# A change to a kernel

A Trainium2 kernel in Tile. Each change is traced through the code before it is run; then its result is given, and at the end why.

## The inputs

From the reference program:

~~~python
kernel_name = 'mk_macaron_d4_jaxref_r8_82cc13'
~~~

The reference program's inputs, by name, type and shape:

~~~text
L0_attn_x: float32 [2, 512, 256]
L0_attn_q_w: float32 [256, 256]
L0_attn_k_w: float32 [256, 256]
L0_attn_v_w: float32 [256, 256]
L0_attn_g_w: float32 [256, 256]
L0_attn_out_w: float32 [256, 256]
L0_attn_fc1_w: float32 [256, 1024]
L0_attn_fc1_b: float32 [1024]
L0_attn_fc2_w: float32 [1024, 256]
L0_attn_fc2_b: float32 [256]
L0_attn_retn_norm_w: float32 [256]
L0_attn_final_norm_w: float32 [256]
L0_ffn_wg_router: float32 [32, 256]
L0_ffn_w_gate: float32 [32, 256, 176]
L0_ffn_w_up: float32 [32, 256, 176]
L0_ffn_w_down: float32 [32, 176, 256]
L0_ffn_ws_gate: float32 [256, 352]
L0_ffn_ws_up: float32 [256, 352]
L0_ffn_ws_down: float32 [352, 256]
L1_attn_Wq: float32 [256, 256]
L1_attn_bq: float32 [256]
L1_attn_Wk: float32 [256, 256]
L1_attn_bk: float32 [256]
L1_attn_Wv: float32 [256, 256]
L1_attn_bv: float32 [256]
L1_attn_Wo: float32 [256, 256]
L1_attn_bo: float32 [256]
L1_attn_Wi: float32 [256, 1]
L1_attn_bi: float32 [1]
L1_ffn_weight: float32 [256, 256]
L1_ffn_bias: float32 [256]
L2_attn_W_in: float32 [256, 1288]
L2_attn_conv_w: float32 [768, 4]
L2_attn_conv_b: float32 [768]
L2_attn_dt_bias: float32 [8]
L2_attn_A_log: float32 [8]
L2_attn_D_param: float32 [8]
L2_attn_norm_w: float32 [512]
L2_attn_W_out: float32 [512, 256]
L2_ffn_wg: float32 [256, 8]
L2_ffn_W: float32 [8, 256, 256]
L2_ffn_b: float32 [8, 256]
L3_attn_in_proj_w: float32 [256, 8512]
L3_attn_conv_w: float32 [4352, 4]
L3_attn_conv_b: float32 [4352]
L3_attn_dt_bias: float32 [64]
L3_attn_A_log: float32 [64]
L3_attn_D_param: float32 [64]
L3_attn_norm_w: float32 [4096]
L3_attn_out_proj_w: float32 [4096, 256]
L3_ffn_gate_w: float32 [8, 256]
L3_ffn_w1: float32 [8, 256, 176]
L3_ffn_w2: float32 [8, 176, 256]
L3_ffn_w3: float32 [8, 256, 176]
L3_ffn_sw1: float32 [256, 176]
L3_ffn_sw2: float32 [176, 256]
L3_ffn_sw3: float32 [256, 176]
~~~

## The kernel

This version passes the check below. Parts that the changes do not touch are left out, as marked.

~~~python
from contextlib import ExitStack, contextmanager, nullcontext
from itertools import groupby
import numpy as np
import concourse.bass as bass
import concourse.tile as tile
from concourse import mybir
F32 = mybir.dt.float32
AF = mybir.ActivationFunctionType
ALU = mybir.AluOpType
AX = mybir.AxisListType
I32 = mybir.dt.int32
PSUM = bass.MemoryType.PSUM
DRAM = bass.MemoryType.DRAM
P = 128
B, S, D = 2, 512, 256
T = B * S
NC = T // P
CB = S // P
KD = D // P
# ... lines 20 to 57 left out
        rows = [(base[:, None, :] * g[:, :, None]).reshape(S, D) for g in (qf, kf)]
# ... lines 59 to 62 left out
class Net:
    def __init__(self, ctx, tc, a, out):
        self.ctx, self.tc, self.nc, self.a, self.out = ctx, tc, tc.nc, a, out
        self.keep = ctx.enter_context(tc.tile_pool(name="keep", bufs=1))
        self.wpool = ctx.enter_context(tc.tile_pool(name="weights", bufs=5))
# ... lines 68 to 78 left out
        self.ident = self.c["ident"]
        self.ones = self.c["le"][:, P : 2 * P]
        self.eps = self.keep.tile([P, 1], F32, name="eps")
        nc.vector.memset(self.eps, EPS)
    def w(self, name):
        return self.wpool.tile([P, WCOLS], F32, tag="w", name=name)
# ... lines 85 to 92 left out
    def evac(self, out, in_):
        self.turn ^= 1
        if self.turn:
            self.nc.vector.tensor_copy(out, in_)
        else:
            self.nc.scalar.copy(out, in_)
    def rsqrt(self, out, in_, scale=1.0):
        self.nc.scalar.activation(out, in_, AF.Sqrt, bias=self.eps, scale=scale)
        self.nc.vector.reciprocal(out, out)
# ... lines 102 to 104 left out
                ps = psum.tile([P, S], F32, tag="mm", name="ps_tr")
# ... lines 106 to 126 left out
        xT = es.enter_context(self.tc.tile_pool(name="xT", bufs=1)).tile([P, KD, T], F32, name="xT")
        with self.tc.tile_pool(name="ln", bufs=1) as p:
# ... lines 129 to 135 left out
        self.rsqrt(r, r, scale=1.0 / D)
# ... lines 137 to 141 left out
        gt = pool.tile([P, NC, e], F32, name="tk_gt")
# ... lines 143 to 160 left out
        ps = psum.tile([P, NC, e], F32, tag="mm", name="ps_lg")
# ... lines 162 to 173 left out
        ps = psum.tile([P, KD, e], F32, tag="mm", name="ps_rt")
# ... lines 175 to 194 left out
        acc = [psA.tile([P, 2, D], F32, tag="acc", name=f"acc{i}") for i in range(2)]
        def front(gv, uv, bw):
            pg = psM.tile([P, S], F32, tag="mm", name="pg")
            pu = psM.tile([P, S], F32, tag="mm", name="pu")
# ... lines 199 to 227 left out
        ct = pool.tile([8, groups, T], F32, name="combT")
        for g in range(groups):
            for half in range(B):
                ps = psum.tile([8, S], F32, tag="mm", name="ps_ct")
# ... lines 232 to 237 left out
    def slot_lists(self, sb, tp, psM, mask, e, n, cap, r):
# ... lines 239 to 242 left out
        GE = P // HI
        NG = e // GE
        pre = tp.tile([P, NC + 1, e], F32, name="sl_pre")
# ... lines 246 to 248 left out
        pos = psM.tile([P, NC + 1, e], F32, tag="mm", name="ps_pos")
        nc.tensor.matmul(pos, self.ones, pre, start=True, stop=False, skip_group_check=True)
# ... lines 251 to 285 left out
            ps = psM.tile([P, GE, LO], F32, tag="mm", name="ps_sl")
# ... lines 287 to 296 left out
        pt = psM.tile([P, nt], F32, tag="mm", name="ps_slt")
# ... lines 298 to 305 left out
    def experts_sparse(self, ew, ps, xes, table, rows, lists, w, ex, f, tiles, per):
        nc = self.nc
        get, put = lists
        FH = f // 2
# ... lines 310 to 384 left out
        units = [(e, tiles[i : i + 2]) for e in ex for i in range(0, len(tiles), 2)]
        N = len(units)
        st, held = {}, {}
        def fetch(n):
            e, js = units[n]
            if e not in held:
                held[e] = load(e)
            st[n] = [held[e], gather(n, e, js)]
# ... lines 393 to 408 left out
    def moe(self, pre, names, E, F, K, FS, PER, tiles, cap, r, scores, scale):
        nc, tc, a = self.nc, self.tc, self.a
        router, wg, wu, wd, sg, su, sd = (a[pre + n] for n in names)
        RW = D + E
        with ExitStack() as es:
# ... lines 414 to 417 left out
            rows = self.dram.tile([r * T, D], F32, name="rows")
# ... lines 419 to 427 left out
            with ExitStack() as fs:
                psA = fs.enter_context(tc.tile_pool(name="f0a", bufs=2, space=PSUM))
                psM = fs.enter_context(tc.tile_pool(name="f0m", bufs=4, space=PSUM))
                psL = fs.enter_context(tc.tile_pool(name="f0l", bufs=2, space=PSUM))
                xT = fs.enter_context(tc.tile_pool(name="xT", bufs=1)).tile([P, KD, T], F32, name="xT")
                work = fs.enter_context(tc.tile_pool(name="f0w", bufs=2))
                sb = fs.enter_context(tc.tile_pool(name="f0", bufs=1))
                with tc.tile_pool(name="ln", bufs=1) as lp:
# ... lines 436 to 463 left out
            with tc.tile_pool(name="f0y", bufs=3) as yp:
                for c in range(NC):
                    y = yp.tile([P, K, D], F32, tag="y8", name="y8")
                    nc.sync.dma_start(y, rv[c, :, :K, :])
                    xc = self.x[:, c, :]
# ... lines 469 to 492 left out
    def l0_attn(self):
        nc, tc, a = self.nc, self.tc, self.a
        pre = "L0_attn_"
        HQ = 32
        NQ = P // HQ
        NG = NH // NQ
        assert NQ == NG
        with ExitStack() as es:
            sb = es.enter_context(tc.tile_pool(name="a0", bufs=1))
            wk = es.enter_context(tc.tile_pool(name="a0w", bufs=2))
            psS = es.enter_context(tc.tile_pool(name="a0s", bufs=1, space=PSUM))
            psM = es.enter_context(tc.tile_pool(name="a0m", bufs=3, space=PSUM))
# ... lines 505 to 515 left out
            nw, fw = self.col(pre + "retn_norm_w", D), self.col(pre + "final_norm_w", D)
# ... lines 517 to 520 left out
            for i in range(2):
                ts.append(sb.tile([P, 2, NH, HQ], F32, name=f"t{i}"))
                nc.gpsimd.memset(ts[i], 0.0)
            for i in range(4):
                vas.append(sb.tile([P, NH, HQ], F32, name=f"va{i}"))
                nc.gpsimd.memset(vas[i], 0.0)
                nc.gpsimd.memset(vas[i][:, :, DH : DH + 1], 1.0)
            for i in range(3):
                kvs.append(sb.tile([P, NG, P], F32, name=f"kv{i}"))
                nc.gpsimd.memset(kvs[i], 0.0)
            h0 = sb.tile([P, NC, D], F32, name="h0")
# ... lines 532 to 549 left out
            def norm(c):
# ... lines 551 to 557 left out
                pt = psM.tile([P, KD, P], F32, tag="mm", name="pt_h")
# ... lines 559 to 564 left out
            def project(c):
                cc, hT = c % CB, S_[c].pop("hT")
                pq = psM.tile([P, 2 * D], F32, tag="mm", name="pq")
                for k in range(KD):
                    nc.tensor.matmul(pq, hT[:, k, :], w1[:, k, 0:2, :], start=(k == 0), stop=(k == KD - 1))
                pv = psM.tile([P, 2, D], F32, tag="mm", name="pv")
                for k in range(KD):
                    nc.tensor.matmul(pv, hT[:, k, :], w1[:, k, 2:4, :], start=(k == 0), stop=(k == KD - 1))
                raw = wk.tile([P, 2 * D], F32, tag="raw", name="raw")
                nc.scalar.copy(raw, pq)
                t1 = wk.tile([P, 2 * D], F32, tag="t1", name="t1")
                t2 = wk.tile([P, 2 * D], F32, tag="t2", name="t2")
                raw2 = raw.rearrange("p (n two) -> p n two", two=2)
                sn2 = tab[:, cc, 1, :].rearrange("p (n two) -> p n two", two=2)
                t22 = t2.rearrange("p (n two) -> p n two", two=2)
                for i in range(2):
                    nc.gpsimd.tensor_tensor(t22[:, :, i], raw2[:, :, 1 - i], sn2[:, :, i], ALU.mult)
                nc.vector.tensor_tensor(t1, pq, tab[:, cc, 0, :], ALU.mult)
                t = ts[c % 2]
                nc.vector.tensor_tensor(
                    t.rearrange("p s h d -> p (s h) d")[:, :, 0:DH],
                    t1.rearrange("p (h d) -> p h d", d=DH),
                    t2.rearrange("p (h d) -> p h d", d=DH),
                    ALU.add,
                )
                va = vas[c % 4]
                nc.scalar.copy(va[:, :, 0:DH], pv[:, 0, :].rearrange("p (h d) -> p h d", h=NH))
                sg = wk.tile([P, D], F32, tag="sg", name="sg", bufs=5)
                nc.scalar.activation(sg, pv[:, 1, :], AF.Silu)
                S_[c].update(t=t, va=va, sg=sg)
            def turn(c):
                cc, t, va = c % CB, S_[c].pop("t"), S_[c]["va"]
                for n, name in ((1, "kT"), (0, "qT")):
                    pt = psM.tile([P, NG, P], F32, tag="mm", name="pt_" + name)
# ... lines 599 to 606 left out
                    pk = psM.tile([P, NG, P], F32, tag="mm", name="pkv")
# ... lines 608 to 636 left out
            def values(c):
                s = S_[c]
                cc, va, sT, qT = c % CB, s.pop("va"), s.pop("sT"), s.pop("qT")
                po = psS.tile([P, NG, P], F32, tag="o", name="po")
                for g in range(NG):
                    for r in range(NQ):
                        nc.tensor.matmul(
# ... lines 644 to 648 left out
                            skip_group_check=True,
                        )
                if cc > 0:
                    for g in range(NG):
                        nc.tensor.matmul(
# ... lines 654 to 658 left out
                            skip_group_check=True,
# ... lines 660 to 662 left out
            def gate(c):
                s = S_[c]
                oT, sg = s.pop("oT"), s.pop("sg")
                pt = psM.tile([P, NG, P], F32, tag="mm", name="pt_o")
# ... lines 667 to 671 left out
                sq = wk.tile([P, NH, DH], F32, tag="sq", name="sq")
# ... lines 673 to 688 left out
            def turn_back(c):
                od = S_[c].pop("od")
                pt = psM.tile([P, KD, P], F32, tag="mm", name="pt_d")
# ... lines 692 to 695 left out
            ssq = sb.tile([P, NC], F32, name="ssq")
            def out(c):
                odT = S_[c].pop("odT")
                pw = psM.tile([P, D], F32, tag="mm", name="pw")
                for k in range(KD):
                    nc.tensor.matmul(pw, odT[:, k, :], w1[:, k, 4, :], start=(k == 0), stop=(k == KD - 1))
                xc, hc = self.x[:, c, :], h0[:, c, :]
                nc.vector.tensor_tensor(hc, hc, pw, ALU.add)
                sq = wk.tile([P, D], F32, tag="hn", name="hsq")
# ... lines 705 to 708 left out
            def mlp_in(b):
# ... lines 710 to 717 left out
                for k in range(KD):
                    pt = psM.tile([P, CB, P], F32, tag="mm", name="pt_m")
# ... lines 720 to 722 left out
            def mlp_up(b, fs):
                if b not in gTs:
                    gTs[b] = wk.tile([P, NF, S], F32, tag="gT", name="gT", bufs=1)
                for f in fs:
                    pf = psS.tile([P, S], F32, tag=f"s{f % 4}", name="pf")
# ... lines 728 to 732 left out
            def mlp_down(b, cs):
                for cc in cs:
                    c = b * CB + cc
                    py = psS.tile([P, D], F32, tag=f"s{cc % 4}", name="py")
# ... lines 737 to 769 left out
    def l1_weights(self):
        nc, tc = self.nc, self.tc
        with tc.tile_pool(name="f1keep", bufs=1) as keep:
            self.bwT = keep.tile([P, KD, D], F32, name="bwT")
            self.hb = self.row("L1_ffn_bias", pool=keep)
            with tc.tile_pool(name="f1p", bufs=1) as sb, tc.tile_pool(name="f1pm", bufs=2, space=PSUM) as psM:
# ... lines 776 to 787 left out
                    ps = psM.tile([P, D], F32, tag="mm", name="ps_bw")
# ... lines 789 to 793 left out
    def l1_ffn(self):
        nc, tc = self.nc, self.tc
        with ExitStack() as es:
            psM = es.enter_context(tc.tile_pool(name="f1m", bufs=8, space=PSUM))
            xT = self.layernorm_T(es, psM)
            nc.vector.tensor_tensor(self.x, self.x, self.hb.unsqueeze(1).to_broadcast([P, NC, D]), ALU.add)
            for c in range(NC):
                ps = psM.tile([P, D], F32, tag="mm", name="ps_y")
# ... lines 802 to 806 left out
    def l1_attn(self):
        nc, tc, a = self.nc, self.tc, self.a
        pre = "L1_attn_"
# ... lines 810 to 813 left out
        with ExitStack() as es:
            psS = es.enter_context(tc.tile_pool(name="a1s", bufs=1, space=PSUM))
            psM = es.enter_context(tc.tile_pool(name="a1m", bufs=2, space=PSUM))
            sb = es.enter_context(tc.tile_pool(name="a1", bufs=1))
            wt = self.w("w4")[:, : KD * 4 * D].rearrange("p (k n d) -> p k n d", k=KD, n=4)
# ... lines 819 to 824 left out
            before = sb.tile([P, CB, S], F32, name="before")
# ... lines 826 to 830 left out
            xT = sb.tile([P, KD, T], F32, name="xT")
            self.transpose_tokens(xn, xT, psM)
            nc.vector.tensor_tensor(self.x, self.x, bo.unsqueeze(1).to_broadcast([P, NC, D]), ALU.add)
            pi = psM.tile([P, NC], F32, tag="mm", name="pi")
# ... lines 835 to 853 left out
                pb = psM.tile([P, S], F32, tag="mm", name="pb")
# ... lines 855 to 884 left out
                    pq = psM.tile([P, S], F32, tag="mm", name="pq")
# ... lines 886 to 897 left out
            for b in range(B):
                px = psM.tile([P, KD + 1, P], F32, tag="mm", name="px")
# ... lines 900 to 919 left out
                pk = psM.tile([P, KD, P], F32, tag="mm", name="pk")
                for m in range(KD):
                    for k in range(KD):
                        nc.tensor.matmul(
                            pk[:, m, :],
                            wt[:, k, 1, m * P : (m + 1) * P],
# ... lines 926 to 931 left out
                for m in range(KD):
                    nc.vector.scalar_tensor_tensor(kT[:, m, :], pk[:, m, :], bk[:, m : m + 1], used, ALU.add, ALU.mult)
                    nc.gpsimd.tensor_tensor(
                        kb[:, m],
                        kT[:, m, :].unsqueeze(1).to_broadcast([P, GH, P]),
                        self.c["hm"].unsqueeze(2).to_broadcast([P, GH, P]),
                        ALU.mult,
                    )
                km.append(kb)
                pv = psM.tile([P, D], F32, tag="mm", name="pv")
                for k in range(KD):
                    nc.tensor.matmul(pv, xk[:, k, :], wt[:, k, 2, :], start=(k == 0), stop=(k == KD - 1))
# ... lines 944 to 950 left out
                va.append(v)
            Q = 4
            NQ = NH // Q
            units = [(c, q) for c in range(NC) for q in range(NQ)]
            st = {}
            po = {}
            mx = sb.tile([P, NC, NH], F32, name="mx")
            def scores(n):
                c, q = units[n]
                g, h0 = q // 2, (q % 2) * Q
                ps = psS.tile([P, Q, P], F32, name=f"ps_s{n % 2}")
                nc.tensor.matmul(
                    ps, qT[:, g, c * P : (c + 1) * P], km[c // CB][:, g, h0 : h0 + Q, :], start=True, stop=True
                )
                m = mx[:, c, q * Q : (q + 1) * Q]
                nc.vector.tensor_reduce(m, ps, AX.X, ALU.max)
                p = sb.tile([P, Q, P], F32, name=f"p{n % 4}")
                nc.vector.tensor_tensor(p, ps, m.unsqueeze(2).to_broadcast([P, Q, P]), ALU.subtract)
                nc.scalar.activation(p, p, AF.Exp)
                st[n] = p
            def turn(n):
                p = st[n]
                pt = psS.tile([P, Q, P], F32, name=f"ps_t{n % 2}")
                for h in range(Q):
                    nc.tensor.transpose(pt[:, h, :], p[:, h, :], self.ident)
                pT = sb.tile([P, Q, P], F32, name=f"pT{n % 2}")
                nc.scalar.copy(pT, pt)
                st[n] = pT
            def values(n):
                c, q = units[n]
                if q == 0:
                    po[c] = psS.tile([P, NH, DH + 1], F32, name=f"po{c % 2}")
                pT = st.pop(n)
                for h in range(Q):
                    nc.tensor.matmul(
                        po[c][:, q * Q + h, :], pT[:, h, :], va[c // CB][:, q * Q + h, :], start=True, stop=True
                    )
                if q == NQ - 1:
                    finish(c, po.pop(c))
            def finish(c, pc):
                em = sb.tile([P, NH], F32, tag="em", name="em", bufs=2)
                nc.scalar.activation(em, mx[:, c, :], AF.Exp, scale=-1.0)
                nc.vector.scalar_tensor_tensor(em, em, float(S - P), pc[:, :, DH], ALU.mult, ALU.add)
                nc.vector.reciprocal(em, em)
                o = sb.tile([P, NH, DH], F32, tag="o", name="o", bufs=2)
                nc.vector.tensor_tensor(
                    o, pc[:, :, 0:DH], em.unsqueeze(2).to_broadcast([P, NH, DH]), ALU.mult
                )
                outs[c] = o.rearrange("p h d -> p (h d)")
            def project(c):
                of = outs.pop(c)
                pt = psM.tile([P, KD, P], F32, tag="mm", name="pt2")
                for k in range(KD):
                    nc.tensor.transpose(pt[:, k, :], of[:, k * P : (k + 1) * P], self.ident)
                oT = sb.tile([P, KD, P], F32, tag="oT", name="oT", bufs=2)
                nc.scalar.copy(oT, pt)
                pw = psM.tile([P, D], F32, tag="mm", name="pw")
                for k in range(KD):
                    nc.tensor.matmul(pw, oT[:, k, :], wt[:, k, 3, :], start=(k == 0), stop=(k == KD - 1))
                nc.vector.tensor_tensor(self.x[:, c, :], self.x[:, c, :], pw, ALU.add)
            outs = {}
            N = len(units)
            for n in range(N + 5):
# ... lines 1014 to 1019 left out
                if n >= 5 and (n - 5) % NQ == NQ - 1:
                    project((n - 5) // NQ)
    @contextmanager
    def l2_weights(self):
        nc, tc, a = self.nc, self.tc, self.a
        E = 8
        pre = "L2_ffn_"
        with tc.tile_pool(name="f2keep", bufs=1) as keep:
# ... lines 1028 to 1030 left out
            nc.sync.dma_start(self.wg8, a[pre + "wg"].rearrange("(k p) e -> p k e", p=P))
            nc.sync.dma_start(self.b8, a[pre + "b"])
            with tc.tile_pool(name="f2pm", bufs=4, space=PSUM) as psM:
                for e0 in range(0, E, 4):
                    wn = self.w("w8")[:, : 4 * KD * D].rearrange("p (e c d) -> p e c d", e=4, c=KD)
                    for e in range(4):
                        nc.sync.dma_start(wn[:, e], a[pre + "W"][e0 + e].rearrange("(c p) d -> p c d", p=P))
                    for k in range(KD):
                        for e2 in range(0, 4, 2):
                            ps = psM.tile([P, 2, KD, P], F32, tag="mm", name="ps_w8")
                            for e in range(2):
                                for c in range(KD):
                                    nc.tensor.transpose(
                                        ps[:, e, c, :], wn[:, e2 + e, c, k * P : (k + 1) * P], self.ident
                                    )
                            self.evac(
# ... lines 1047 to 1050 left out
    def l2_ffn(self):
        nc, tc = self.nc, self.tc
        E = 8
        with ExitStack() as es:
            psM = es.enter_context(tc.tile_pool(name="f2m", bufs=8, space=PSUM))
            xT = self.layernorm_T(es, psM)
            sb = es.enter_context(tc.tile_pool(name="f2", bufs=1))
            lg = self.logits(sb, psM, xT, self.wg8, E)
            m = sb.tile([P, NC], F32, name="m")
            oh = sb.tile([P, NC, E], F32, name="oh")
            bc = m.unsqueeze(2).to_broadcast([P, NC, E])
            nc.vector.tensor_reduce(m, lg, AX.X, ALU.max)
            nc.vector.tensor_tensor(oh, lg, bc, ALU.is_equal)
            nc.vector.tensor_tensor(lg, lg, bc, ALU.subtract)
            nc.scalar.activation(lg, lg, AF.Exp)
            nc.vector.tensor_tensor(oh, oh, self.c["desc"].unsqueeze(1).to_broadcast([P, NC, E]), ALU.mult)
            nc.vector.tensor_reduce(m, oh, AX.X, ALU.max)
            nc.vector.tensor_tensor(oh, oh, bc, ALU.is_equal)
            nc.vector.tensor_reduce(m, lg, AX.X, ALU.add)
            nc.vector.reciprocal(m, m)
            nc.vector.tensor_tensor(lg, lg, bc, ALU.mult)
            nc.vector.scalar_tensor_tensor(lg, lg, 0.5, oh, ALU.mult, ALU.mult)
            combT = self.comb_transposed(sb, psM, lg, 1)
            for c in range(NC):
                cs = slice(c * P, (c + 1) * P)
                xc = self.x[:, c, :]
                pb = psM.tile([P, D], F32, tag="mm", name="pb")
                nc.tensor.matmul(pb, combT[:, 0, cs], self.b8, start=True, stop=True)
                nc.vector.tensor_tensor(xc, xc, pb, ALU.add)
                for e2 in range(E // 2):
                    ps = psM.tile([P, 2, D], F32, tag="mm", name="ps_y")
                    for k in range(KD):
                        nc.tensor.matmul(
                            ps, xT[:, k, cs], self.w8T[:, k, 2 * e2 : 2 * e2 + 2, :], start=(k == 0), stop=(k == KD - 1)
                        )
                    for e in range(2):
                        ei = 2 * e2 + e
                        nc.vector.scalar_tensor_tensor(
                            xc, ps[:, e, :], lg[:, c, ei : ei + 1], xc, ALU.mult, ALU.add
                        )
    def mamba(self, pre, win, wout, nh):
        nc, tc, a = self.nc, self.tc, self.a
        HP, HG = 64, 8
        DI = nh * HP
        NG = nh // HG
# ... lines 1096 to 1108 stand in the diff
            cw = sb.tile([P, NX + 2, 4], F32, name="cw")
            nc.gpsimd.dma_start(cw, a[pre + "conv_w"].rearrange("(m p) w -> p m w", p=P))
            cb = sb.tile([P, NX + 2], F32, name="cb")
# ... lines 1112 to 1160 stand in the diff
                for k in range(KD):
# ... lines 1162 to 1175 stand in the diff
            Bt = sb.tile([P, NC, P], F32, name="Bt")
# ... lines 1177 to 1183 stand in the diff
                pm = psM.tile([P, CB, P], F32, tag="mm", name="pm")
                for cc in range(CB):
                    cs = slice(b * S + cc * P, b * S + (cc + 1) * P)
                    bt = BT[:, cc * P : (cc + 1) * P]
                    nc.tensor.transpose(pb[:, cc, :], bt, self.ident)
                    nc.tensor.matmul(pm[:, cc, :], bt, CT[:, cs], start=True, stop=True)
                nc.scalar.copy(Bt[:, b * CB : (b + 1) * CB, :], pb)
                nc.vector.tensor_tensor(
                    M[:, b * CB : (b + 1) * CB, :],
                    pm,
# ... lines 1194 to 1346 stand in the diff
        self.mamba("L3_attn_", "in_proj_w", "out_proj_w", 64)
    def store(self):
        self.nc.sync.dma_start(
            self.out.rearrange("b (c p) d -> p b c d", p=P), self.x.rearrange("p (b c) d -> p b c d", b=B)
        )
STAGES = [
    "l0_ffn", "l0_attn", "l0_ffn",
    "l1_ffn", "l1_attn", "l1_ffn",
    "l2_ffn", "l2_attn", "l2_ffn",
    "l3_ffn", "l3_attn", "l3_ffn",
]
def macaron_kernel(tc, a, out, stages=STAGES):
    with ExitStack() as ctx:
        net = Net(ctx, tc, a, out)
        for layer, parts in groupby(stages, lambda s: s[:2]):
            with getattr(net, layer + "_weights", nullcontext)():
                for s in parts:
                    getattr(net, s)()
        net.store()
def build(inputs, stages=STAGES):
    import concourse.bacc as bacc
    nc = bacc.Bacc("TRN2", target_bir_lowering=False, num_devices=1)
    given = {**inputs, "cst": _const_array(), "tab": _retention_tables()}
    arrays, args = {}, {}
    for name, v in given.items():
        v = np.ascontiguousarray(v)
        arrays[f"in_{name}_dram"] = v
        args[name] = nc.dram_tensor(f"in_{name}_dram", v.shape, mybir.dt.from_np(v.dtype), kind="ExternalInput").ap()
    out = nc.dram_tensor("out_0_dram", (B, S, D), F32, kind="ExternalOutput").ap()
# ... lines 1376 to 1383 left out
~~~

## The check

Each version is built for the chip and then run in the instruction-level simulator with its race detector on. The run must end, and the outputs must be finite and agree with the reference within bounds. A version can fail by a data race, a semaphore race, a deadlock, NaN or inf, wrong values, a read of memory that it has not written, or a refusal by the build. The simulator fills memory that was never written with NaN and refuses most reads of bytes that still belong to an earlier tile. Tile gives a tile its slot at its first write; tiles of one tag take their slots in the order in which the code first writes them, while other ready work may be reordered; a deadlock over slots is found when the kernel is built. The race detector takes semaphore waits and drains, with what follows from them, as order. Queue order serves between TensorE's matmuls and transposes, except in the row-tile case below; on another engine it does not order a compute instruction's write after an earlier compute instruction's read, whatever the distance. It also counts as data races, when nothing orders them, two engines on one PSUM bank and 32-partition quadrant, reads included; two matmuls from different row tiles of one tiling mode into one bank and quadrant; and two Pool instructions in which different Q7 cores both read or both write the same 16 partitions, the cores being counted from each operand's start partition. A wait on an engine's compute instruction covers its earlier compute instructions. Most reads of SBUF or PSUM bytes last written under another tensor's name are refused, padding included.

## Change 1, to the kernel above

~~~diff
--- before.py
+++ after.py
@@ -1096,13 +1096,15 @@
         GC = HG * HP
         NM = GC // P
         NX = DI // P
+        HUGE = 3.0e38
         win, wout = a[pre + win], a[pre + wout]
         with ExitStack() as es:
             psM = es.enter_context(tc.tile_pool(name=pre + "m", bufs=4, space=PSUM))
             xT = self.layernorm_T(es, psM)
             sb = es.enter_context(tc.tile_pool(name=pre + "s", bufs=1))
-            psD = es.enter_context(tc.tile_pool(name=pre + "d", bufs=2, space=PSUM))
+            dram = es.enter_context(tc.tile_pool(name=pre + "h", bufs=1, space=DRAM))
             psY = es.enter_context(tc.tile_pool(name=pre + "y", bufs=2, space=PSUM))
+            psA = es.enter_context(tc.tile_pool(name=pre + "a", bufs=1, space=PSUM))
             NB = 2 * P + nh
             wb = self.w("wb")[:, : KD * NB].rearrange("p (k f) -> p k f", k=KD)
             nc.sync.dma_start(wb, win[:, 2 * DI :].rearrange("(k p) f -> p k f", p=P))
@@ -1112,49 +1114,78 @@
             nc.gpsimd.dma_start(cb, a[pre + "conv_b"].rearrange("(m p) -> p m", p=P))
             nw = sb.tile([P, NX], F32, name="nw")
             nc.gpsimd.dma_start(nw, a[pre + "norm_w"].rearrange("(m p) -> p m", p=P))
-            prm = sb.tile([P, 3, nh], F32, name="prm")
-            for n, name in enumerate(("dt_bias", "A_log", "D_param")):
+            prm = sb.tile([P, 2, nh], F32, name="prm")
+            for n, name in enumerate(("dt_bias", "A_log")):
                 nc.gpsimd.dma_start(prm[:, n, :], a[pre + name].partition_broadcast(P))
+            dcol = sb.tile([P, NX], F32, name="dcol")
+            for i in range(2):
+                nc.gpsimd.dma_start(
+                    dcol[i * HP : (i + 1) * HP, :],
+                    a[pre + "D_param"].rearrange("(m two) -> two m", two=2)[i].partition_broadcast(HP),
+                )
             dt = sb.tile([P, NC, nh], F32, name="dt")
             dA = sb.tile([P, NC, nh], F32, name="dA")
-            tmp = es.enter_context(ExitStack())
-            tp = tmp.enter_context(tc.tile_pool(name=pre + "t", bufs=1))
-            t1 = tp.tile([P, NC, nh], F32, name="dt1")
-            t2 = tp.tile([P, NC, nh], F32, name="dt2")
-            t3 = tp.tile([P, NC, nh], F32, name="dt3")
-            pd = psM.tile([P, NC, nh], F32, tag="mm", name="pd")
-            for c in range(NC):
-                for k in range(KD):
-                    nc.tensor.matmul(
-                        pd[:, c, :], xT[:, k, c * P : (c + 1) * P], wb[:, k, 2 * P :], start=(k == 0), stop=(k == KD - 1)
-                    )
-            nc.vector.tensor_tensor(t1, pd, prm[:, 0, :].unsqueeze(1).to_broadcast([P, NC, nh]), ALU.add)
-            nc.vector.tensor_scalar(dt, t1, 0.0, None, ALU.max)
-            nc.vector.scalar_tensor_tensor(t2, t1, -1.0, t1, ALU.mult, ALU.min)
-            nc.scalar.activation(t1, t2, AF.Exp)
-            nc.vector.tensor_scalar(t2, t1, 1.0, None, ALU.add)
-            nc.scalar.activation(dA, t2, AF.Ln)
-            nc.vector.tensor_scalar(t2, t2, 1.0, None, ALU.subtract)
-            nc.vector.tensor_scalar(t3, t2, 0.0, None, ALU.is_equal)
-            nc.vector.tensor_tensor(t2, t2, t3, ALU.add)
-            nc.vector.tensor_tensor(dA, dA, t3, ALU.add)
-            nc.vector.reciprocal(t2, t2)
-            nc.vector.tensor_tensor(dA, dA, t2, ALU.mult)
-            nc.vector.tensor_tensor(dA, dA, t1, ALU.mult)
-            nc.vector.tensor_tensor(dt, dt, dA, ALU.add)
-            nc.scalar.activation(prm[:, 1, :], prm[:, 1, :], AF.Exp)
-            nc.vector.scalar_tensor_tensor(
-                dA, dt, -1.0, prm[:, 1, :].unsqueeze(1).to_broadcast([P, NC, nh]), ALU.mult, ALU.mult
-            )
-            ecum = sb.tile([P, NC, nh], F32, name="ecum")
             dec = sb.tile([P, NC, nh], F32, name="dec")
             cd = sb.tile([P, NC, nh], F32, name="cd")
-            for out, lhsT in ((ecum, self.c["le"][:, :P]), (dec, self.c["gt"]), (cd, self.ones)):
-                ps = psM.tile([P, NC, nh], F32, tag="mm", name="ps_dec")
-                nc.tensor.matmul(ps, lhsT, dA, start=True, stop=True)
-                nc.scalar.activation(out, ps, AF.Exp)
-            nc.vector.tensor_tensor(dec, dec, dt, ALU.mult)
-            tmp.close()
+            jb = sb.tile([P, NC, nh], F32, name="jb")
+            rows = dram.tile([2, NG, NC, HG * P], F32, name="rows")
+            with tc.tile_pool(name=pre + "t", bufs=1) as tp:
+                t1 = tp.tile([P, NC, nh], F32, name="dt1")
+                t2 = tp.tile([P, NC, nh], F32, name="dt2")
+                t3 = tp.tile([P, NC, nh], F32, name="dt3")
+                pd = psM.tile([P, NC, nh], F32, tag="mm", name="pd")
+                for c in range(NC):
+                    for k in range(KD):
+                        nc.tensor.matmul(
+                            pd[:, c, :], xT[:, k, c * P : (c + 1) * P], wb[:, k, 2 * P :], start=(k == 0), stop=(k == KD - 1)
+                        )
+                nc.vector.tensor_tensor(t1, pd, prm[:, 0, :].unsqueeze(1).to_broadcast([P, NC, nh]), ALU.add)
+                nc.vector.tensor_scalar(dt, t1, 0.0, None, ALU.max)
+                nc.vector.scalar_tensor_tensor(t2, t1, -1.0, t1, ALU.mult, ALU.min)
+                nc.scalar.activation(t1, t2, AF.Exp)
+                nc.vector.tensor_scalar(t2, t1, 1.0, None, ALU.add)
+                nc.scalar.activation(dA, t2, AF.Ln)
+                nc.vector.tensor_scalar(t2, t2, 1.0, None, ALU.subtract)
+                nc.vector.tensor_scalar(t3, t2, 0.0, None, ALU.is_equal)
+                nc.vector.tensor_tensor(t2, t2, t3, ALU.add)
+                nc.vector.tensor_tensor(dA, dA, t3, ALU.add)
+                nc.vector.reciprocal(t2, t2)
+                nc.vector.tensor_tensor(dA, dA, t2, ALU.mult)
+                nc.vector.tensor_tensor(dA, dA, t1, ALU.mult)
+                nc.vector.tensor_tensor(dt, dt, dA, ALU.add)
+                nc.vector.tensor_scalar(t1, dt, 1e-18, None, ALU.max)
+                nc.scalar.activation(jb, t1, AF.Ln)
+                nc.scalar.activation(prm[:, 1, :], prm[:, 1, :], AF.Exp)
+                nc.vector.scalar_tensor_tensor(
+                    dA, dt, -1.0, prm[:, 1, :].unsqueeze(1).to_broadcast([P, NC, nh]), ALU.mult, ALU.mult
+                )
+                cr = tp.tile([nh, 2, T], F32, name="cr")
+                for b in range(B):
+                    ps = psM.tile([nh, S], F32, tag="mm", name="ps_row")
+                    for cc in range(CB):
+                        nc.tensor.matmul(
+                            ps[:, cc * P : (cc + 1) * P],
+                            dA[:, b * CB + cc, :],
+                            self.c["le"][:, :P],
+                            start=True,
+                            stop=True,
+                        )
+                    nc.vector.tensor_copy(cr[:, 0, b * S : (b + 1) * S], ps)
+                    nc.scalar.activation(cr[:, 1, b * S : (b + 1) * S], ps, AF.Exp)
+                for i in range(2):
+                    for g in range(NG):
+                        nc.sync.dma_start(
+                            rows[i, g].rearrange("c (h t) -> h c t", t=P),
+                            cr[g * HG : (g + 1) * HG, i, :].rearrange("h (c t) -> h c t", t=P),
+                        )
+                ps = psM.tile([P, NC, nh], F32, tag="mm", name="ps_cum")
+                nc.tensor.matmul(ps, self.c["le"][:, :P], dA, start=True, stop=True)
+                nc.vector.tensor_tensor(jb, jb, ps, ALU.subtract)
+                for out, lhsT in ((dec, self.c["gt"]), (cd, self.ones)):
+                    ps = psM.tile([P, NC, nh], F32, tag="mm", name="ps_dec")
+                    nc.tensor.matmul(ps, lhsT, dA, start=True, stop=True)
+                    nc.scalar.activation(out, ps, AF.Exp)
+                nc.vector.tensor_tensor(dec, dec, dt, ALU.mult)
             wk = es.enter_context(tc.tile_pool(name=pre + "w", bufs=2))
             def conv(wv, m, b, out):
                 pp = psM.tile([P, S], F32, tag="mm", name="pp")
@@ -1162,14 +1193,11 @@
                     nc.tensor.matmul(
                         pp, wv[:, k, :], xT[:, k, b * S : (b + 1) * S], start=(k == 0), stop=(k == KD - 1)
                     )
-                raw = wk.tile([P, 3 + S], F32, tag="raw", name="raw")
-                nc.gpsimd.memset(raw[:, 0:3], 0.0)
-                nc.scalar.copy(raw[:, 3:], pp)
-                acc = wk.tile([P, S], F32, tag="cacc", name="cacc", bufs=1)
-                nc.vector.tensor_scalar(acc, raw[:, 3:], cw[:, m, 3:4], None, ALU.mult)
-                for w in range(3):
+                acc = wk.tile([P, S], F32, tag="cacc", name="cacc")
+                nc.scalar.mul(acc, pp, cw[:, m, 3:4])
+                for w in range(2, -1, -1):
                     nc.vector.scalar_tensor_tensor(
-                        acc, raw[:, w : w + S], cw[:, m, w : w + 1], acc, ALU.mult, ALU.add
+                        acc[:, 3 - w :], pp[:, : S - 3 + w], cw[:, m, w : w + 1], acc[:, 3 - w :], ALU.mult, ALU.add
                     )
                 nc.scalar.activation(out, acc, AF.Silu, bias=cb[:, m : m + 1])
             CT = sb.tile([P, T], F32, name="CT")
@@ -1177,7 +1205,7 @@
             M = sb.tile([P, NC, P], F32, name="M")
             for b in range(B):
                 bs = slice(b * S, (b + 1) * S)
-                BT = wk.tile([P, S], F32, tag="xc", name="BT")
+                BT = wk.tile([P, S], F32, tag="sq", name="BT")
                 conv(wb[:, :, 0:P], NX, b, BT)
                 conv(wb[:, :, P : 2 * P], NX + 1, b, CT[:, bs])
                 pb = psM.tile([P, CB, P], F32, tag="mm", name="pb")
@@ -1194,153 +1222,199 @@
                     self.c["le"][:, :P].unsqueeze(1).to_broadcast([P, CB, P]),
                     ALU.mult,
                 )
-            yacc = sb.tile([P, NC, D], F32, name="yacc")
-            ssq = sb.tile([P, NC, NG], F32, name="ssq")
-            le4 = self.c["le"][:, :P].unsqueeze(1).to_broadcast([P, 4, P])
             def bp(t):
                 return t.unsqueeze(2).to_broadcast([P, HG, HP])
-            def load_group(g):
+            def new_unit(b, g):
                 wt = self.w("wt")
-                wz = wt[:, : KD * GC].rearrange("p (k f) -> p k f", k=KD)
-                wx = wt[:, KD * GC : 2 * KD * GC].rearrange("p (k f) -> p k f", k=KD)
-                wo = wt[:, 2 * KD * GC : 2 * KD * GC + NM * D].rearrange("p (c d) -> p c d", d=D)
+                u = {"g": g, "b": b}
+                u["wz"] = wt[:, : KD * GC].rearrange("p (k f) -> p k f", k=KD)
+                u["wx"] = wt[:, KD * GC : 2 * KD * GC].rearrange("p (k f) -> p k f", k=KD)
+                u["wo"] = wt[:, 2 * KD * GC : 2 * KD * GC + NM * D].rearrange("p (c d) -> p c d", d=D)
                 gc = slice(g * GC, (g + 1) * GC)
-                nc.sync.dma_start(wx, win[:, DI + g * GC : DI + (g + 1) * GC].rearrange("(k p) f -> p k f", p=P))
-                nc.sync.dma_start(wz, win[:, gc].rearrange("(k p) f -> p k f", p=P))
-                nc.sync.dma_start(wo, wout[gc, :].rearrange("(c p) d -> p c d", p=P))
-                for m in range(NM):
-                    nc.vector.tensor_scalar(
-                        wo[:, m, :], wo[:, m, :], nw[:, g * NM + m : g * NM + m + 1], None, ALU.mult
-                    )
-                return wz, wx, wo
-            def new_unit(g, b, weights):
-                u = {"g": g, "b": b, "w": weights}
-                u["xt"] = wk.tile([P, CB, GC], F32, tag="xt", name="xt")
-                u["sg"] = wk.tile([P, CB, GC], F32, tag="sg", name="sg")
+                nc.sync.dma_start(
+                    u["wx"], win[:, DI + g * GC : DI + (g + 1) * GC].rearrange("(k p) f -> p k f", p=P)
+                )
+                nc.sync.dma_start(u["wz"], win[:, gc].rearrange("(k p) f -> p k f", p=P))
+                nc.sync.dma_start(u["wo"], wout[gc, :].rearrange("(c p) d -> p c d", p=P))
+                u["xt"] = self.w("xt")[:, : CB * GC].rearrange("p (c f) -> p c f", c=CB)
+                u["xc"] = wk.tile([P, NM, S], F32, tag="xc", name="xc")
                 u["state"] = wk.tile([P, HG, HP], F32, tag="state", name="state")
                 return u
             def prep_front(u, m):
-                wz, wx, _ = u["w"]
-                u["xc"] = wk.tile([P, S], F32, tag="xc", name="xc")
-                conv(wx[:, :, m * P : (m + 1) * P], u["g"] * NM + m, u["b"], u["xc"])
-                c = u["b"] * CB + m
-                pz = psM.tile([P, GC], F32, tag="mm", name="pz")
-                for k in range(KD):
-                    nc.tensor.matmul(
-                        pz, xT[:, k, c * P : (c + 1) * P], wz[:, k, :], start=(k == 0), stop=(k == KD - 1)
-                    )
-                nc.scalar.activation(u["sg"][:, m, :], pz, AF.Silu)
+                wo, g = u["wo"], u["g"]
+                conv(u["wx"][:, :, m * P : (m + 1) * P], g * NM + m, u["b"], u["xc"][:, m, :])
+                nc.vector.tensor_scalar(
+                    wo[:, m, :], wo[:, m, :], nw[:, g * NM + m : g * NM + m + 1], None, ALU.mult
+                )
             def prep_back(u, m):
                 pt = psM.tile([P, CB, P], F32, tag="mm", name="pt")
                 for cc in range(CB):
-                    nc.tensor.transpose(pt[:, cc, :], u["xc"][:, cc * P : (cc + 1) * P], self.ident)
-                self.evac(u["xt"][:, :, m * P : (m + 1) * P], pt)
-            def chunk_front(u, cc):
+                    nc.tensor.transpose(pt[:, cc, :], u["xc"][:, m, cc * P : (cc + 1) * P], self.ident)
+                nc.scalar.copy(u["xt"][:, :, m * P : (m + 1) * P], pt)
+            def fetch(u, cc):
                 c = u["b"] * CB + cc
-                hs = slice(u["g"] * HG, (u["g"] + 1) * HG)
-                k = {"u": u, "cc": cc, "c": c, "hs": hs}
-                k["x3"] = x3 = u["xt"][:, cc, :].rearrange("p (h d) -> p h d", h=HG)
-                k["xdt"] = wk.tile([P, HG, HP], F32, tag="xdt", name="xdt")
-                nc.vector.tensor_tensor(k["xdt"], x3, bp(dt[:, c, hs]), ALU.mult)
-                k["y"] = wk.tile([P, HG, HP], F32, tag="y", name="y", bufs=3)
-                k["lm"] = []
-                for q in range(HG // 4):
-                    h0 = u["g"] * HG + q * 4
-                    r = wk.tile([P, 4, P], F32, tag="r", name="r")
-                    nc.gpsimd.tensor_tensor(
-                        r, dA[:, c, h0 : h0 + 4].unsqueeze(2).to_broadcast([P, 4, P]), le4, ALU.mult
-                    )
-                    pf = psD.tile([P, 4, P], F32, tag="pf", name="pf")
-                    nc.tensor.matmul(pf, self.c["gt"], r, start=True, stop=True)
-                    lm = wk.tile([P, 4, P], F32, tag="lm", name="lm", bufs=4)
-                    nc.scalar.activation(lm, pf, AF.Exp)
-                    nc.vector.tensor_tensor(lm, lm, M[:, c, :].unsqueeze(1).to_broadcast([P, 4, P]), ALU.mult)
-                    k["lm"].append(lm)
-                nc.gpsimd.tensor_tensor(k["y"], x3, bp(prm[:, 2, hs]), ALU.mult)
+                k = {"u": u, "cc": cc, "c": c, "hs": slice(u["g"] * HG, (u["g"] + 1) * HG)}
+                k["lm"] = wk.tile([P, HG, P], F32, tag="lm", name="lm", bufs=3)
+                nc.sync.dma_start(k["lm"].rearrange("p h t -> p (h t)"), rows[0, u["g"], c].partition_broadcast(P))
+                if cc > 0:
+                    k["ce"] = wk.tile([P, HG, P], F32, tag="ce", name="ce", bufs=3)
+                    nc.sync.dma_start(
+                        k["ce"].rearrange("p h t -> p (h t)"), rows[1, u["g"], c].partition_broadcast(P)
+                    )
                 return k
-            def chunk_main(k):
-                u, cc, c, hs, y, state = k["u"], k["cc"], k["c"], k["hs"], k["y"], k["u"]["state"]
-                if cc < CB - 1:
-                    xd = wk.tile([P, HG, HP], F32, tag="xd", name="xd", bufs=1)
-                    nc.vector.tensor_tensor(xd, k["x3"], bp(dec[:, c, hs]), ALU.mult)
-                if cc > 0:
-                    po = psM.tile([P, HG, HP], F32, tag="mm", name="po")
-                    nc.tensor.matmul(po, CT[:, c * P : (c + 1) * P], state, start=True, stop=True)
-                    yo = wk.tile([P, HG, HP], F32, tag="yo", name="yo", bufs=1)
-                    nc.vector.tensor_tensor(yo, po, bp(ecum[:, c, hs]), ALU.mult)
-                    nc.vector.tensor_tensor(y, y, yo, ALU.add)
-                py = psY.tile([P, HG, HP], F32, tag="py", name="py")
-                for h in range(HG):
-                    nc.tensor.matmul(py[:, h, :], k["lm"][h // 4][:, h % 4, :], k["xdt"][:, h, :], start=True, stop=True)
+            def decays(k):
+                c, hs, lm = k["c"], k["hs"], k["lm"]
+                nc.gpsimd.tensor_tensor(lm, lm, jb[:, c, hs].unsqueeze(2).to_broadcast([P, HG, P]), ALU.add)
+                nc.scalar.activation(lm, lm, AF.Exp)
+                nc.vector.scalar_tensor_tensor(
+                    lm, lm, HUGE, M[:, c, :].unsqueeze(1).to_broadcast([P, HG, P]), ALU.min, ALU.mult
+                )
+                if k["cc"] > 0:
+                    ct = CT[:, c * P : (c + 1) * P].unsqueeze(1).to_broadcast([P, HG, P])
+                    nc.gpsimd.tensor_tensor(k["ce"], k["ce"], ct, ALU.mult)
+            def z_gate(k):
+                u, c = k["u"], k["c"]
+                pz = psM.tile([P, NM, P], F32, tag="mm", name="pz")
+                for m in range(NM):
+                    for kk in range(KD):
+                        nc.tensor.matmul(
+                            pz[:, m, :],
+                            u["wz"][:, kk, m * P : (m + 1) * P],
+                            xT[:, kk, c * P : (c + 1) * P],
+                            start=(kk == 0),
+                            stop=(kk == KD - 1),
+                        )
+                k["sg"] = wk.tile([P, NM, P], F32, tag="sg", name="sg")
+                nc.scalar.activation(k["sg"], pz, AF.Silu)
+                if k["cc"] < CB - 1:
+                    k["xd"] = wk.tile([P, HG, HP], F32, tag="xd", name="xd")
+                    x3 = u["xt"][:, k["cc"], :].rearrange("p (h d) -> p h d", h=HG)
+                    nc.vector.tensor_tensor(k["xd"], x3, bp(dec[:, c, k["hs"]]), ALU.mult)
+            def main(k):
+                u, cc, c, state = k["u"], k["cc"], k["c"], k["u"]["state"]
+                py = k["py"] = psY.tile([P, NM, P], F32, tag="py", name="py")
+                for m in range(NM):
+                    srcs = [(u["xt"][:, cc, :], k["lm"])]
+                    if cc > 0:
+                        srcs.append((state.rearrange("p h d -> p (h d)"), k["ce"]))
+                    for n, (w, v) in enumerate(srcs):
+                        for i in range(2):
+                            h = 2 * m + i
+                            nc.tensor.matmul(
+                                py[i * HP : (i + 1) * HP, m, :],
+                                w[:, h * HP : (h + 1) * HP],
+                                v[:, h, :],
+                                start=(m == 0 and n == 0),
+                                stop=(n == len(srcs) - 1),
+                                skip_group_check=True,
+                            )
                 if cc < CB - 1:
                     pst = psM.tile([P, HG, HP], F32, tag="mm", name="pst")
-                    nc.tensor.matmul(pst, Bt[:, c, :], xd, start=True, stop=True)
+                    nc.tensor.matmul(pst, Bt[:, c, :], k["xd"], start=True, stop=True)
                     if cc == 0:
                         nc.scalar.copy(state, pst)
                     else:
-                        nc.vector.tensor_tensor(state, state, bp(cd[:, c, hs]), ALU.mult)
+                        nc.gpsimd.tensor_tensor(state, state, bp(cd[:, c, k["hs"]]), ALU.mult)
                         nc.vector.tensor_tensor(state, state, pst, ALU.add)
-                nc.vector.tensor_tensor(y, y, py, ALU.add)
-                k["yf"] = yf = y.rearrange("p h d -> p (h d)")
-                sg = u["sg"][:, cc, :]
-                nc.vector.tensor_tensor(yf, yf, sg, ALU.mult)
-                nc.scalar.activation(sg, yf, AF.Square, accum_out=ssq[:, c, u["g"] : u["g"] + 1])
-            def chunk_turn(k):
-                pt = psM.tile([P, NM, P], F32, tag="mm", name="pt2")
+            sqs = sb.tile([P, CB, GC], F32, name="sqs")
+            def finish(k):
+                u, cc, py = k["u"], k["cc"], k["py"]
+                y = k["y"] = wk.tile([P, NM, P], F32, tag="y", name="y")
                 for m in range(NM):
-                    nc.tensor.transpose(pt[:, m, :], k["yf"][:, m * P : (m + 1) * P], self.ident)
-                k["yT"] = wk.tile([P, NM, P], F32, tag="yT", name="yT")
-                self.evac(k["yT"], pt)
-            def chunk_tail(k):
-                c, wo = k["c"], k["u"]["w"][2]
-                pw = psM.tile([P, D], F32, tag="mm", name="pw")
+                    n = u["g"] * NM + m
+                    nc.vector.scalar_tensor_tensor(
+                        y[:, m, :],
+                        u["xc"][:, m, cc * P : (cc + 1) * P],
+                        dcol[:, n : n + 1],
+                        py[:, m, :],
+                        ALU.mult,
+                        ALU.add,
+                    )
+                nc.vector.tensor_tensor(y, y, k["sg"], ALU.mult)
+                yf = y.rearrange("p m t -> p (m t)")
+                if u["g"] == 0:
+                    nc.scalar.activation(sqs[:, cc, :], yf, AF.Square)
+                else:
+                    sq = wk.tile([P, GC], F32, tag="sq", name="sq")
+                    nc.scalar.activation(sq, yf, AF.Square)
+                    nc.gpsimd.tensor_tensor(sqs[:, cc, :], sqs[:, cc, :], sq, ALU.add)
+            yacc = [psA.tile([P, 2, D], F32, name=f"yacc{i}") for i in range(CB // 2)]
+            def project(k):
+                u, cc = k["u"], k["cc"]
                 for m in range(NM):
-                    nc.tensor.matmul(pw, k["yT"][:, m, :], wo[:, m, :], start=(m == 0), stop=(m == NM - 1))
-                if k["u"]["g"] == 0:
-                    nc.scalar.copy(yacc[:, c, :], pw)
-                else:
-                    nc.vector.tensor_tensor(yacc[:, c, :], yacc[:, c, :], pw, ALU.add)
+                    nc.tensor.matmul(
+                        yacc[cc // 2][:, cc % 2, :],
+                        k["y"][:, m, :],
+                        u["wo"][:, m, :],
+                        start=(u["g"] == 0 and m == 0 and cc % 2 == 0),
+                        stop=(u["g"] == NG - 1 and m == NM - 1),
+                        skip_group_check=True,
+                    )
+            def add_row(b):
+                pr = psM.tile([P, CB], F32, tag="mm", name="pr")
+                for cc in range(CB):
+                    for m in range(NM):
+                        nc.tensor.matmul(
+                            pr[:, cc : cc + 1],
+                            sqs[:, cc, m * P : (m + 1) * P],
+                            self.ones[:, 0:1],
+                            start=(m == 0),
+                            stop=(m == NM - 1),
+                        )
+                rs = wk.tile([P, CB], F32, tag="rs", name="rs")
+                self.rsqrt(rs, pr, scale=1.0 / DI)
+                for cc in range(CB):
+                    xc = self.x[:, b * CB + cc, :]
+                    nc.vector.scalar_tensor_tensor(
+                        xc, yacc[cc // 2][:, cc % 2, :], rs[:, cc : cc + 1], xc, ALU.mult, ALU.add
+                    )
             assert NM == CB
-            units = [(g, b) for g in range(NG) for b in range(B)]
-            weights = load_group(0)
-            u = new_unit(0, 0, weights)
+            us = {}
+            order = [(b, g) for b in range(B) for g in range(NG)]
+            steps = [(n, cc) for n in range(len(order)) for cc in range(CB)]
+            NS = len(steps)
+            def unit(n):
+                if n not in us:
+                    us[n] = new_unit(*order[n])
+                return us[n]
+            ks = {}
+            def chunk(s):
+                if s < NS and s not in ks:
+                    ks[s] = fetch(unit(steps[s][0]), steps[s][1])
+            unit(0)
+            chunk(0)
+            chunk(1)
             for m in range(NM):
-                prep_front(u, m)
-                prep_back(u, m)
-            now = chunk_front(u, 0)
-            before = None
-            for n in range(len(units)):
-                nxt = None
-                if n + 1 < len(units):
-                    g, b = units[n + 1]
-                    if b == 0:
-                        weights = load_group(g)
-                    nxt = new_unit(g, b, weights)
-                for cc in range(CB):
-                    if nxt:
-                        prep_front(nxt, cc)
-                    if before:
-                        chunk_turn(before)
-                    chunk_main(now)
-                    if before:
-                        chunk_tail(before)
-                    before = now
-                    if nxt:
-                        prep_back(nxt, cc)
-                    if cc + 1 < CB:
-                        now = chunk_front(u, cc + 1)
-                    elif nxt:
-                        now = chunk_front(nxt, 0)
-                u = nxt
-            chunk_turn(before)
-            chunk_tail(before)
-            rs = sb.tile([P, NC], F32, name="rs")
-            nc.vector.tensor_reduce(rs, ssq, AX.X, ALU.add)
-            self.rsqrt(rs, rs, scale=1.0 / DI)
-            for c in range(NC):
-                nc.vector.scalar_tensor_tensor(
-                    self.x[:, c, :], yacc[:, c, :], rs[:, c : c + 1], self.x[:, c, :], ALU.mult, ALU.add
-                )
+                prep_front(us[0], m)
+                if m:
+                    prep_back(us[0], m - 1)
+            decays(ks[0])
+            back = (us[0], NM - 1)
+            for s in range(NS + 1):
+                if s > 0:
+                    finish(ks[s - 1])
+                if s == NS:
+                    break
+                n, cc = steps[s]
+                nxt = n + 1 < len(order)
+                chunk(s + 2)
+                if nxt:
+                    prep_front(unit(n + 1), cc)
+                if back:
+                    prep_back(*back)
+                    back = None
+                z_gate(ks[s])
+                if s > 0:
+                    project(ks.pop(s - 1))
+                    if n and cc == 0 and order[n][1] == 0:
+                        add_row(order[n - 1][0])
+                main(ks[s])
+                if nxt:
+                    back = (us[n + 1], cc)
+                if s + 1 < NS:
+                    decays(ks[s + 1])
+            project(ks.pop(NS - 1))
+            add_row(B - 1)
     def l2_attn(self):
         self.mamba("L2_attn_", "W_in", "W_out", 8)
     def l3_attn(self):
~~~

### Trace

1. Hunks in order.
- H1: adds `HUGE`; drops PSUM pool `psD` (2 banks); adds a DRAM pool and PSUM pool `psA` (bufs=1).
- H2: `prm` shrinks to 2 rows; new `dcol`, `jb`, DRAM `rows`, `cr`, `ps_row`, `ps_cum`; `ecum` removed.
- H3: `conv` reads `pp` from PSUM directly; `raw` removed; `cacc` goes to 2 slots.
- H4: `BT` moves to tag "sq".
- H5: new unit, fetch, decays, z_gate, main, finish, project and add_row. `xt` moves to `wpool` tag "w". `yacc` moves to PSUM. The driver loop is new, ordered (b, g).

2. Constants. HP=64, HG=8, GC=512, NM=4=CB, NC=8. L2 has nh=8, NG=1, NX=4. L3 has nh=64, NG=8, NX=32.

3. PSUM banks. psM takes 4 and psY takes 2. `yacc0` and `yacc1` are [P,2,256] fp32, 2 KiB each, one bank apiece. The total is 8 of 8. `ps_row` is 2 KiB and `ps_cum` at nh=64 is 512 columns, one bank each. `l2_weights` wraps `l2_attn`; the line holding its yield is left out, so a PSUM pool open around it is not shown. The old total was also 8.

4. SBUF per partition, L3. wk holds cacc 4 KiB, sq 4, xc 2×8=16, state 4, lm 3×4=12, ce 12, sg 4, xd 4, y 4, about 64 KiB.
- The old wk held raw 4, cacc 2, xc 4, xt 16, sg 16, state 4, xdt 4, y 6, r 4, lm 8, xd 2, yo 2, yT 4, about 76 KiB.
- In sb, `sqs` (8 KiB) replaces `yacc` (8 KiB) and `jb` replaces `ecum`.
- `tp` grows by `cr` (8 KiB) but closes before wk opens. The peak falls.

5. Size of the "w" slot. `xt` needs CB·GC=2048 columns. `wt` already uses 1024+1024+1024=3072, so it fits.

6. `dcol`. In "(m two) -> two m", row i holds head 2m+i, with NX elements (nh/2 = 4 or 32). It is written to partitions 64i to 64i+63, so both halves are written. The source has stride 2 plus a partition broadcast, at most 64×32 short descriptors. The Trainium skill, page "DMA: Bandwidth & Descriptors", says a strided last dimension lowers to one descriptor per element and that a source may repeat. Channel block n holds heads 2n and 2n+1, which matches `dcol[:, n]`.

7. `ps_row`. The output is [nh,128] = dAᵀ·le, the inclusive cumulative sum per head. Four start=True matmuls go to disjoint columns and none accumulates, so clearing bits harms no data. The copy on VectorE and the Exp on ScalarE read the same bank, and Tile serialises a same-bank pair of two engines within a tile. Every byte of `cr[:nh]` is written over b=0,1. The DMAs fill `rows[i,g]` as (c, h, t) for all i and g, before `fetch` reads them under the name `rows`.

8. Values in `decays`. `jb[j] = ln dt_j − cum_j`, and `lm[j,h,t] = exp(cum_t − cum_j + ln dt_j)`.
- For t ≥ j the exponent is at most ln dt, so the result is finite.
- For t < j, cum_t − cum_j is positive. The old form, `gt` times the masked `r`, summed only over j<s≤t and gave 0 there.
- Can the exponent now exceed 88.7? It equals the sum of dt·exp(A_log) over up to 127 tokens. With dt = softplus near 0.7 and A=1 that is about 89, and a larger A gives far more.
- The input draws are not printed. The line `ALU.min, ALU.mult` with `HUGE` exists for this overflow.
- min(inf, 3e38)·M is 0 where M is 0, and the `le` multiply zeroes M there. The output stays finite, but `nc.scalar.activation(lm, lm, AF.Exp)` would first write inf into `lm`. That is an inf on the way.
- Whether an intermediate inf stops the run, the Trainium skill does not say; the check as stated requires finite outputs.

9. `conv`. Tap w has shift 3−w. For w=2 it does `acc[:,1:] += pp[:, :511]`, and for w=0 `acc[:,3:] += pp[:, :509]`. The lengths match, and the result equals the old zero padding. Each op has one PSUM tensor input. `nc.scalar.mul` takes a [P,1] pointer scale and writes all of `acc` first.

10. `main`.
- At m=0, n=0, both i=0 (partitions 0–63) and i=1 (64–127) have start=True. Per the Trainium skill, page "PSUM — Partial Sum Buffer", each clears the bank's bits only on its own quadrants.
- At m=0, n=1 the bits are set, so it accumulates.
- At m=1..3, n=0 the columns are clear, so it overwrites, and n=1 then adds.
- K=128 for both sources, so these are column tiles of one row tile.
- The state term is stateᵀ·(C·exp cum_t), which is correct. `xt` against `lm` already carries dt.
- `state` is read before its update, and Tile orders that pair.

11. `yacc` accumulation.
- At g=0, cc=0, m=0 the start flag clears bank 0. At cc=1 the columns are clear, so it overwrites and then adds. cc=2 does the same on bank 1.
- Later g add onto set bits.
- At the b switch, step s has cc=0 and g=0. There `project(s−1)` completes b=0 and `add_row(0)` reads. The first project of b=1 comes at s+1.
- `finish(s)` overwrites `sqs[:,0]` at s+1, after `add_row`.
- `pr` groups run one column after another, each finished before the next start.

12. Slots of tag "w" (5).
- First writes run wb, wt0, xt0, wt1, xt1, wt2, and so on.
- `wb` is released after the B/C convolutions, which need nothing from the units.
- At s=2, `chunk(4)` finds unit 1 already made at s=0. Unit 2 is made at s=4.
- At s=4 the live tiles are wt0 (last read by `project(3)` in s=4), xt0 (last read in `main(3)`), wt1, xt1 and wt2. That is 5.
- xt2 is first written at s=5, after both of unit 0's tiles are free.
- Whether another "w" tile stays live from outside is in lines left out. With 4 slots, wt2 takes xt0's slot, already free.

13. Tag "xc" (2 slots). xc2 is first written at s=4 in `prep_front`. The last read of xc0 is `finish(3)` at the top of s=4, which comes earlier, so there is no cycle. `xt` block m=3 of unit 1 is written by `prep_back` at s=4, before `z_gate(4)` reads it.

14. Remaining tags.
- lm and ce (3 slots): `chunk(s+2)` needs the slot of s−1, freed by `main(s−1)`.
- state (2 slots): first written in `main` at cc=0 and read from cc=1.
- sg, y and py are freed by finish or project one step later.
- BT shares "sq" at the same 2 KiB and is dead before `sq` is used.

15. GpSimd operands. `lm`, `jb`, `ce`, `CT`, `state`, `cd`, `sqs` and `sq` are all in SBUF and start at partition 0, so each core keeps its own 16 partitions. `state += pst` stays on VectorE.

16. Weighing. No race, deadlock, unwritten read or overflow of space follows from steps 3–7 and 9–15. The one exposure is the Exp of step 8, which probably produces inf in `lm`; the min with `HUGE` and the zero in `M` remove it before any matmul reads it. The riskiest accumulation is `yacc`, closed by `start=(u["g"] == 0 and m == 0 and cc % 2 == 0)`. The forecast is a pass on finite outputs, with an intermediate inf as the close alternative.

Verdict before the run: it passes the check (chance of passing: 50 in 100).

### Result

The version produced NaN or inf.

~~~text
NonfiniteError: dt.float32@lm_9461_set:[[1024, 128], [1, 1024]]_acted has 10820 nonfinite elements, 8.2550048828125%
~~~

## Trying a fix

Step 8 found this. The message's `lm`, 1024 = HG·P columns on 128 partitions, is the in-place Exp output; its 10820 nonfinite elements arise before `HUGE` clips. The exponent needs the cap: entries with t ≥ j cannot exceed ln dt, and `M` discards the others.

~~~diff
--- before.py
+++ after.py
@@ -1097,5 +1097,5 @@
         NM = GC // P
         NX = DI // P
-        HUGE = 3.0e38
+        EMAX = 80.0
         win, wout = a[pre + win], a[pre + wout]
         with ExitStack() as es:
@@ -1266,7 +1266,8 @@
                 c, hs, lm = k["c"], k["hs"], k["lm"]
                 nc.gpsimd.tensor_tensor(lm, lm, jb[:, c, hs].unsqueeze(2).to_broadcast([P, HG, P]), ALU.add)
+                nc.vector.tensor_scalar(lm, lm, EMAX, None, ALU.min)
                 nc.scalar.activation(lm, lm, AF.Exp)
-                nc.vector.scalar_tensor_tensor(
-                    lm, lm, HUGE, M[:, c, :].unsqueeze(1).to_broadcast([P, HG, P]), ALU.min, ALU.mult
+                nc.vector.tensor_tensor(
+                    lm, lm, M[:, c, :].unsqueeze(1).to_broadcast([P, HG, P]), ALU.mult
                 )
                 if k["cc"] > 0:
~~~

Exp now sees at most 80 and writes at most about 5.5e34, and a product with the zero in `M` is zero. Kept entries stay far below 80 unless dt is absurd, so their values do not move. No tile or slot is added; Tile orders the extra VectorE write. Left over are rounding in the difference of two cumulative sums and a later fault that the stop hid, chiefly in the accumulation of `yacc`. A pass is the likelier outcome. Chance of passing: 72 in 100.

The patched version passed the check.

The run confirms that with the exponent capped at 80 before the Exp the version meets every test of the check; the patched version was not run on a chip. It cures the fault, since the inf is no longer made. It gives up the fused `ALU.min, ALU.mult` for two VectorE instructions and keeps the rest of the change. The other new Exps take sums of `dA`, which are not positive, and need no cap.

## Why change 1 failed

The deciding rule comes from the message: a nonfinite activation result stops the run, whatever masks it afterwards. The kernel before the change took the exponent from `gt` times the masked `r`, which gave 0 for t < j and a sum of nonpositive `dA` elsewhere.

By the code, min(inf, `HUGE`) times a zero of `M` is 0, so likely only the checker objects (not run on a chip).

The trace in hindsight. Step 8 found the overflow and called it "an inf on the way", then set it aside with "the check as stated requires finite outputs". The check's list of failures has "NaN or inf" as an entry of its own and does not confine it to the outputs. Step 16 still forecast a pass because the min and `M` "remove it before any matmul reads it". That holds for the values but does not answer that entry of the list.

Step 8's example was also too weak to prove overflow: 127×0.7 = 88.9, and adding ln dt = −0.36 gives about 88.5, below 88.7. The stronger printed sign was `HUGE` applied after the Exp, which is of use only if the Exp overflows.

The bank, SBUF and slot counts of steps 3, 4 and 12–14 held: the patched version left them as they were and passed, and no second fault showed. One sentence of step 14 is false for `ce`: no `ce` is made at cc = 0, so `chunk(s+2)` does not take the slot of s−1 but that of an older step (step 5 takes the slot of step 1). That slot is free earlier still, so no deadlock follows.

To carry over. When a change exponentiates a difference of cumulative sums over a full block and masks afterwards, bound the exponent on the masked side and check that the clamp stands before the Exp. Under this check an inf written by the activation fails the run even if the next instruction removes it.
